# A change to a kernel

A Trainium2 kernel in Tile for eight cores. Each change is traced through the code before it is run; then its result is given, and at the end why.

## The inputs

From the reference program:

~~~python
kernel_name = 'mk_audio_tower_d1_tok_aud1d512_r4_1fe26c'
~~~

The reference program's inputs, by name, type and shape, before any split over the cores:

~~~text
x: bfloat16 [64, 5000]
L0_tok_weight: bfloat16 [16, 5000, 128]
L0_tok_bias: bfloat16 [16, 128]
L0_tok_mask: bfloat16 [5000, 128]
L0_attn_gamma: bfloat16 [128]
L0_attn_w_qkv: bfloat16 [128, 1536]
L0_attn_b_qkv: bfloat16 [1536]
L0_attn_w_a: bfloat16 [128, 512]
L0_attn_b_a: bfloat16 [512]
L0_attn_w_out: bfloat16 [512, 128]
L0_attn_b_out: bfloat16 [128]
L0_ffn_Ws: bfloat16 [128, 8]
L0_ffn_bs: bfloat16 [8]
L0_ffn_W1: bfloat16 [8, 128, 512]
L0_ffn_b1: bfloat16 [8, 512]
L0_ffn_W2: bfloat16 [8, 512, 128]
L0_ffn_b2: bfloat16 [8, 128]
~~~

## The kernel

This version passes the check below.

~~~python
import concourse.bass as bass
import concourse.tile as tile
from concourse import mybir
from concourse.masks import make_identity
BF = mybir.dt.bfloat16
F32 = mybir.dt.float32
U32 = mybir.dt.uint32
ALU = mybir.AluOpType
ACTF = mybir.ActivationFunctionType
PSUM = bass.MemoryType.PSUM
NOSYNC = mybir.DependencyClass.NoSync
ALL = [list(range(8))]
G8 = ("core_a", "core_b", "hbm")
CH = 5
NQ = 125
QA = 112
E = 16
B = 64
T = 128
GROUPS = (2, 2, 2, 2, 2, 2, 1, 1, 1, 1)
SMALL = (("L0_attn_b_qkv", 0, 1536), ("L0_attn_b_a", 1536, 512), ("L0_attn_b_out", 2048, 128),
         ("L0_ffn_bs", 2176, 8), ("L0_attn_gamma", 2184, 128))
BANKS = ((0, 8), (8, 15), (15, 16))
def input_shard_spec():
    return {
        "x": (None, G8),
        "L0_tok_weight": (None, G8, None),
        "L0_tok_mask": (G8, None),
    }
def after(tc, dma, inst, why, cls=mybir.DependencyClass.Sync):
    tc.add_manual_dep(dma.ins, inst.ins.name,
                      mybir.DependencyInfo(cls, mybir.DependencyReason.DATA), reason=why)
def kernel(tc, ins, outs):
    nc = tc.nc
    x, W, mask = ins["x"], ins["L0_tok_weight"], ins["L0_tok_mask"]
    out = outs[0]
    W1, W2 = ins["L0_ffn_W1"], ins["L0_ffn_W2"]
    flat = "p a b -> p (a b)"
    with tc.sbuf_pool(name="sb", bufs=1) as sb, tc.tile_pool(name="ps", bufs=1, space=PSUM) as ps:
        wz = sb.tile([128, 512], BF, name="wz")
        nc.vector.memset(wz[:], 0.0)
        rows = sb.tile([128, 1536 + 512 + 128 + 8 + 128], BF, name="rows")
        nc.vector.memset(rows[:, :1536], 0.0)
        nc.vector.memset(rows[:, 1536:], 0.0)
        tb = sb.tile([128, 128], BF, name="tb")
        nc.vector.memset(tb[:], 0.0)
        onesq = sb.tile([128, 128], BF, name="onesq")
        nc.vector.memset(onesq[:], 1.0)
        nwarm = [0]
        def keep_warm(n, tag):
            if n:
                nwarm[0] += 1
                wp = ps.tile([128, 512], F32, name=f"wp{nwarm[0]}", tag=tag)
                for _ in range(n):
                    nc.tensor.matmul(wp[:], wz[:, :128], wz[:], start=True, stop=True)
        with tc.manual_schedule(engines={mybir.EngineType.PE, mybir.EngineType.DVE, mybir.EngineType.Activation, mybir.EngineType.SP}):
            wv = W[:, :, :].rearrange("e (q c) p -> q e (c p)", c=CH)
            mview = mask[:, :].rearrange("(q c) p -> q (c p)", c=CH)
            wt = sb.tile([128, E, CH * 128], BF, name="wt")
            mk = sb.tile([128, CH * 128], BF, name="mk")
            xs = sb.tile([B, NQ * CH], BF, name="xs")
            nc.scalar.dma_start(out=xs[:], in_=x[:, :])
            nc.sync.dma_start(out=mk[:QA], in_=mview[:QA])
            nc.scalar.dma_start(out=mk[QA:NQ], in_=mview[QA:])
            nc.sync.dma_start(out=wt[:QA, 0:2], in_=wv[:QA, 0:2])
            nc.scalar.dma_start(out=wt[QA:NQ, 0:4], in_=wv[QA:, 0:4])
            nc.sync.dma_start(out=wt[:QA, 2:4], in_=wv[:QA, 2:4])
            nc.scalar.dma_start(out=wt[QA:NQ, 4:], in_=wv[QA:, 4:])
            nc.scalar.preload_act_table_set("natural_log_exp_and_others")
            e0 = 0
            for n in GROUPS:
                if e0 >= 4:
                    nc.sync.dma_start(out=wt[:QA, e0:e0 + n], in_=wv[:QA, e0:e0 + n])
                e0 += n
            wa = sb.tile([128, 512], BF, name="wa")
            nc.sync.dma_start(out=wa[:], in_=ins["L0_attn_w_a"][:, :])
            wqkv = sb.tile([128, 1536], BF, name="wqkv")
            nc.sync.dma_start(out=wqkv[:], in_=ins["L0_attn_w_qkv"][:, :])
            ident = sb.tile([128, 128], BF, name="ident")
            make_identity(nc, ident[:])
            for nm, o, n in SMALL[:2]:
                first = nc.gpsimd.dma_start(out=rows[:1, o:o + n], in_=ins[nm][:].unsqueeze(0))
            sel = sb.tile([128, 8, 8, 2], BF, name="sel")
            for i in range(2):
                after(tc, nc.gpsimd.tensor_copy(out=sel[:, :, :, i], in_=ident[:, i * 8:(i + 1) * 8]
                                                .unsqueeze(2).to_broadcast([128, 8, 8])), first, 'issue order', NOSYNC)
            cen = sb.tile([128, 128], BF, name="cen")
            cen_i = nc.gpsimd.tensor_scalar(out=cen[:], in0=ident[:], scalar1=-1.0 / 128.0, scalar2=None, op0=ALU.add)
            after(tc, cen_i, first, 'issue order', NOSYNC)
            after(tc, nc.gpsimd.dma_start(out=tb[:E], in_=ins["L0_tok_bias"][:, :]), cen_i, 'issue order', NOSYNC)
            for nm, o, n in SMALL[2:]:
                after(tc, nc.gpsimd.dma_start(out=rows[:1, o:o + n], in_=ins[nm][:].unsqueeze(0)), cen_i, 'issue order', NOSYNC)
            off = {nm: o for nm, o, n in SMALL}
            def row(nm, a, n):
                return rows[:, off[nm] + a:off[nm] + a + n]
            wsr = sb.tile([128, 8], BF, name="wsr")
            after(tc, nc.gpsimd.dma_start(out=wsr[:], in_=ins["L0_ffn_Ws"][:, :]), cen_i, 'issue order', NOSYNC)
            b1 = sb.tile([128, 512], BF, name="b1")
            nc.vector.memset(b1[:], 0.0)
            after(tc, nc.gpsimd.dma_start(out=b1[:8], in_=ins["L0_ffn_b1"][:, :]), cen_i, 'issue order', NOSYNC)
            b2 = sb.tile([128, 128], BF, name="b2")
            nc.vector.memset(b2[:], 0.0)
            after(tc, nc.gpsimd.dma_start(out=b2[:8], in_=ins["L0_ffn_b2"][:, :]), cen_i, 'issue order', NOSYNC)
            avg = sb.tile([128, 128], BF, name="avg")
            nc.vector.memset(avg[:], 1.0 / 128.0)
            tri = sb.tile([128, 8, 16], BF, name="tri")
            nc.vector.memset(tri[:], 1.0)
            nc.gpsimd.affine_select(out=tri[:], in_=tri[:], compare_op=ALU.is_ge, fill=0.0, base=0,
                                    pattern=[[16, 8], [1, 16]], channel_multiplier=-1)
            nc.gpsimd.affine_select(out=tri[:], in_=tri[:], compare_op=ALU.is_ge, fill=0.0, base=0,
                                    pattern=[[-16, 8], [0, 16]], channel_multiplier=1)
            cm = sb.tile([128, 32], BF, name="cm")
            trif = tri[:].rearrange(flat)
            for g in range(4):
                r = slice(g * 32, (g + 1) * 32)
                nc.gpsimd.tensor_copy(out=cm[r], in_=trif[r, r])
            ohT = sb.tile([128, 128], BF, name="ohT")
            nc.vector.memset(ohT[:], 0.0)
            ohk = sb.tile([128, 2, 128], BF, name="ohk")
            nc.vector.memset(ohk[:], 0.0)
            io8 = sb.tile([128, 8], F32, name="io8")
            nc.gpsimd.iota(io8[:], pattern=[[1, 8]], base=0, channel_multiplier=0,
                           allow_small_or_imprecise_dtypes=True)
            pk = sb.tile([8, 2], F32, name="pk")
            nc.gpsimd.tensor_tensor(out=pk[:], in0=ident[:8, 0:2], in1=ident[:8, 2:4], op=ALU.add)
            nc.gpsimd.tensor_tensor(out=pk[:], in0=pk[:], in1=ident[:8, 4:6], op=ALU.add)
            nc.gpsimd.tensor_tensor(out=pk[:], in0=pk[:], in1=ident[:8, 6:8], op=ALU.add)
            dia = sb.tile([128, 8, 128], BF, name="dia")
            for e in range(8):
                nc.scalar.activation(out=dia[:, e], in_=ident[:], func=ACTF.Copy, scale=float(e + 1), bias=-1.0)
            keep_warm(6, "b4")
            xtp = ps.tile([128, CH, B], BF, name="xtp", tag="b0")
            xv = xs[:].rearrange("b (q c) -> b c q", c=CH)
            for c in range(CH):
                nc.tensor.transpose(xtp[:NQ, c], xv[:, c], ident[:B, :B])
            xt = sb.tile([128, CH, B], BF, name="xt")
            nc.vector.tensor_copy(out=xt[:NQ], in_=xtp[:NQ])
            keep_warm(5, "b4")
            hp = [ps.tile([128, b - a, B], F32, name=f"hp{i}", tag=t)
                  for i, ((a, b), t) in enumerate(zip(BANKS, ("b1", "b2", "b3")))]
            mine = sb.tile([128, 8, 8, 8, 2], BF, name="mine")
            recv = sb.tile([128, 8 * T], BF, name="recv")
            bt = sb.tile([128, 128], BF, name="bt")
            kp = ps.tile([128, 4, 128], F32, name="kp", tag="b4")
            vp = ps.tile([128, 512], F32, name="vp", tag="b6")
            az0 = ps.tile([128, 256], F32, name="az0", tag="b7")
            qp = ps.tile([128, 4, 128], F32, name="qp", tag="b0")
            def bias_rows(step):
                if step == 2:
                    nc.tensor.matmul(vp[:], onesq[:], row("L0_attn_b_qkv", 1024, 512), start=True, stop=False)
                    for c in range(4):
                        nc.tensor.matmul(kp[:, c], row("L0_attn_b_qkv", 512 + c * 128, 128), onesq[:], start=(c == 0),
                                         stop=False, skip_group_check=True)
                if step == 3:
                    for c in range(4):
                        nc.tensor.matmul(qp[:, c], row("L0_attn_b_qkv", c * 128, 128), onesq[:], start=(c == 0),
                                         stop=False, skip_group_check=True)
                if step == 4:
                    nc.tensor.matmul(az0[:], onesq[:], row("L0_attn_b_a", 0, 256), start=True, stop=False)
                    btp = ps.tile([128, 128], F32, name="btp", tag="b5")
                    nc.tensor.matmul(btp[:], tb[:], sel[:].rearrange("k j b i -> k (j b i)"), start=True, stop=True)
                    nc.scalar.copy(out=bt[:], in_=btp[:])
            e0 = 0
            bk = 0
            for gi, n in enumerate(GROUPS):
                wm = sb.tile([128, n, CH * 128], BF, name=f"wm{gi}")
                nc.vector.tensor_tensor(out=wm[:NQ], in0=wt[:NQ, e0:e0 + n],
                                        in1=mk[:NQ].unsqueeze(1).to_broadcast([NQ, n, CH * 128]), op=ALU.mult)
                for k in range(n):
                    e = e0 + k
                    a, b = BANKS[bk]
                    for c in range(CH):
                        nc.tensor.matmul(hp[bk][:, e - a], wm[:NQ, k, c * 128:(c + 1) * 128], xt[:NQ, c],
                                         start=(e == a and c == 0), stop=(e == b - 1 and c == CH - 1),
                                         skip_group_check=True)
                    if e == b - 1:
                        dst = mine[:, :, a % 8:(b - 1) % 8 + 1, :, a // 8].rearrange("p s j b -> p j s b")
                        src = hp[bk][:].rearrange("p j (s b) -> p j s b", b=8)
                        if bk < 2:
                            nc.scalar.copy(out=dst, in_=src)
                        else:
                            nc.vector.tensor_copy(out=dst, in_=src)
                        bk += 1
                e0 += n
                keep_warm((1, 2, 0, 0, 0, 0, 0, 0, 0, 0)[gi], "b5")
                bias_rows(gi)
            with tc.collective(replica_groups=ALL, shared_outs=[recv[:]], sems=1) as cc:
                (rs,) = cc.sems
                inc = cc.remote_dma_broadcast_einops(recv[:], mine[:].rearrange("p s j b i -> p (s j b i)"), remote_sem=rs,
                                                     rearrange="R p (S t) -> S p (R t)")
                cc.wait_inc(rs, inc, acquire=[recv[:]])
            keep_warm(2, "b2")
            gp = ps.tile([128, 17], F32, name="gp", tag="b2")
            nc.tensor.matmul(gp[:, 0:1], row("L0_attn_gamma", 0, 128), onesq[:, :1], start=True, stop=False,
                             skip_group_check=True)
            nc.tensor.matmul(gp[:, 1:9], onesq[:], row("L0_ffn_bs", 0, 8), start=False, stop=False, skip_group_check=True)
            nc.tensor.matmul(gp[:, 9:17], cen[:], wsr[:], start=False, stop=True, skip_group_check=True)
            gps = sb.tile([128, 17], F32, name="gps")
            nc.scalar.copy(out=gps[:], in_=gp[:])
            gam = gps[:, 0:1]
            bsb = gps[:, 1:9]
            wsc = gps[:, 9:17]
            h = ps.tile([128, 128], F32, name="h", tag="b1")
            hT = ps.tile([128, 128], F32, name="hT", tag="b3")
            nc.tensor.matmul(h[:], onesq[:], row("L0_attn_b_out", 0, 128), start=True, stop=False, skip_group_check=True)
            nc.tensor.matmul(hT[:], row("L0_attn_b_out", 0, 128), onesq[:], start=True, stop=False, skip_group_check=True)
            blocks = [bt[:]] + [recv[:, r * T:(r + 1) * T] for r in range(8)]
            hc = ps.tile([128, 128], F32, name="hc", tag="b5")
            var = ps.tile([128, 128], F32, name="var", tag="b2")
            def residual(bs):
                for i in bs:
                    nc.tensor.matmul(h[:], blocks[i], ident[:], start=False, stop=False, skip_group_check=True)
                    nc.tensor.matmul(hT[:], ident[:], blocks[i], start=False, stop=False, skip_group_check=True)
            for i, blk in enumerate(blocks):
                red = nc.tensor.matmul(hc[:], cen[:], blk, start=(i == 0), stop=(i == 8))
            sq = sb.tile([128, 128], BF, name="sq")
            nc.scalar.activation(out=sq[:], in_=hc[:], func=ACTF.Square)
            gh = sb.tile([128, 128], F32, name="gh")
            nc.vector.tensor_scalar(out=gh[:], in0=hc[:], scalar1=gam, scalar2=None, op0=ALU.mult)
            residual(range(0, 2))
            nc.tensor.matmul(var[:], avg[:], sq[:], start=True, stop=True)
            lv = sb.tile([128, 128], F32, name="lv")
            nc.scalar.activation(out=lv[:], in_=var[:], func=ACTF.Ln, bias=1e-36)
            sbc = sb.tile([128, 128], F32, name="sbc")
            nc.scalar.activation(out=sbc[:], in_=lv[:], func=ACTF.Exp, scale=-0.5)
            xT = sb.tile([128, 128], BF, name="xT")
            jt = "p (j t) -> p j t"
            nc.vector.scalar_tensor_tensor(out=xT[:].rearrange("p (t j) -> p j t", j=8),
                                           in0=sbc[:].rearrange(jt, j=8),
                                           scalar=(1e-5 * 1e-24 / 128.0) ** -0.5, in1=gh[:].rearrange(jt, j=8),
                                           op0=ALU.min, op1=ALU.mult)
            residual(range(2, 9))
            az1 = ps.tile([128, 256], F32, name="az1", tag="b5")
            nc.tensor.matmul(az1[:], onesq[:], row("L0_attn_b_a", 256, 256), start=True, stop=False)
            az = (az0, az1)
            wo = sb.tile([128, 4, 128], BF, name="wo")
            after(tc, nc.sync.dma_start(out=wo[:], in_=ins["L0_attn_w_out"][:, :].rearrange("(c p) d -> p c d", p=128)),
                  red, "behind the exchange")
            w1 = sb.tile([128, 8, 512], BF, name="w1")
            w2 = sb.tile([128, 8, 4, 128], BF, name="w2")
            w1v = W1[:, :, :].rearrange("e d f -> d e f")
            w2v = W2[:, :, :].rearrange("e (p c) d -> p e c d", c=4)
            for i in range(2):
                after(tc, nc.sync.dma_start(out=w1[:, i * 4:(i + 1) * 4], in_=w1v[:, i * 4:(i + 1) * 4]),
                      red, "behind the exchange")
            for i in range(2):
                after(tc, nc.sync.dma_start(out=w2[:, i * 4:(i + 1) * 4], in_=w2v[:, i * 4:(i + 1) * 4]),
                      red, "behind the exchange")
            for i in range(2):
                f = slice(i * 256, (i + 1) * 256)
                nc.tensor.matmul(az[i][:], xT[:], wa[:, f], start=False, stop=True)
            for c in range(4):
                nc.tensor.matmul(kp[:, c], wqkv[:, 512 + c * 128:512 + (c + 1) * 128], xT[:], start=False, stop=(c == 3),
                                 skip_group_check=True)
            for c in range(4):
                nc.tensor.matmul(qp[:, c], wqkv[:, c * 128:(c + 1) * 128], xT[:], start=False, stop=(c == 3),
                                 skip_group_check=True)
            u = sb.tile([128, 512], BF, name="u")
            uc = sb.tile([128, 512], BF, name="uc")
            la = sb.tile([128, 512], BF, name="la")
            L = [ps.tile([128, 2, 128], F32, name=f"L{i}", tag=("b2", "b5")[i]) for i in range(2)]
            qb = sb.tile([128, 4, 128], BF, name="qb")
            ac = sb.tile([128, 4, 128], BF, name="ac")
            ai = sb.tile([128, 4, 128], F32, name="ai")
            qs = sb.tile([128, 4, 128], BF, name="qs")
            ks = sb.tile([128, 4, 128], BF, name="ks")
            vs = sb.tile([128, 512], BF, name="vs")
            for i in range(2):
                f = slice(i * 256, (i + 1) * 256)
                nc.scalar.activation(out=u[:, f], in_=az[i][:], func=ACTF.Exp, scale=-1.0)
                nc.vector.tensor_scalar(out=uc[:, f], in0=u[:, f], scalar1=1e10 - 1.0, scalar2=None, op0=ALU.min)
            for i in range(2):
                f = slice(i * 256, (i + 1) * 256)
                nc.scalar.activation(out=la[:, f], in_=uc[:, f], func=ACTF.Ln, bias=1.0)
                for c in (2 * i, 2 * i + 1):
                    nc.tensor.matmul(L[i][:, c % 2], la[:, c * 128:(c + 1) * 128], trif, start=(c % 2 == 0),
                                     stop=(c % 2 == 1), skip_group_check=True)
            nc.vector.tensor_scalar(out=qb[:], in0=qp[:], scalar1=0.125, scalar2=None, op0=ALU.mult)
            nc.tensor.matmul(vp[:], xT[:], wqkv[:, 1024:1536], start=False, stop=True)
            for i in range(2):
                s = slice(2 * i, 2 * i + 2)
                nc.scalar.activation(out=ai[:, s], in_=L[i][:], func=ACTF.Exp)
                nc.vector.scalar_tensor_tensor(out=ks[:, s], in0=ai[:, s], scalar=1e8, in1=kp[:, s],
                                               op0=ALU.min, op1=ALU.mult)
                nc.scalar.activation(out=ac[:, s], in_=L[i][:], func=ACTF.Exp, scale=-1.0)
                nc.vector.tensor_tensor(out=qs[:, s], in0=qb[:, s], in1=ac[:, s], op=ALU.mult)
            nc.scalar.copy(out=vs[:], in_=vp[:])
            cmv = cm[:].unsqueeze(1).to_broadcast([128, 2, 32])
            keep_warm(3, "b0")
            at = [sb.tile([128, 4, 32], BF, name=f"at{par}") for par in range(2)]
            grp = [slice(g * 32, (g + 1) * 32) for g in range(4)]
            for i in range(2):
                cc_ = slice(2 * i, 2 * i + 2)
                sc_ = [ps.tile([128, 2, 32], F32, name=f"s{i}{par}", tag=(("b7", "b0"), ("b2", "b5"))[i][par])
                       for par in range(2)]
                for c in (2 * i, 2 * i + 1):
                    for tk in grp:
                        for par in range(2):
                            lo = par * 64
                            nc.tensor.matmul(sc_[par][tk, c % 2], ks[lo:lo + 64, c, tk], qs[lo:lo + 64, c, tk],
                                             start=True, stop=True, tile_position=(lo, tk.start))
                for par in range(2):
                    nc.vector.tensor_tensor(out=at[par][:, cc_], in0=sc_[par][:], in1=cmv, op=ALU.mult)
            os_ = sb.tile([128, 4, 128], BF, name="os_")
            op_ = [ps.tile([128, 4, 32], F32, name=f"op{g}", tag=("b4", "b7", "b0", "b6")[g]) for g in range(4)]
            for i in range(2):
                for c in (2 * i, 2 * i + 1):
                    for par in range(2):
                        hd = 2 * c + par
                        for g, tk in enumerate(grp):
                            nc.tensor.matmul(op_[g][par * 64:(par + 1) * 64, c], vs[tk, hd * 64:(hd + 1) * 64],
                                             at[par][tk, c], start=True, stop=True, tile_position=(tk.start, par * 64))
            for g, tk in enumerate(grp):
                dst = os_[:].rearrange("p c (j t) -> p c t j", j=8)[:, :, g * 4:(g + 1) * 4]
                src = op_[g][:].rearrange("p c (t j) -> p c t j", j=8)
                if g % 2 == 0:
                    nc.scalar.copy(out=dst, in_=src)
                else:
                    nc.vector.tensor_copy(out=dst, in_=src)
            keep_warm(1, "b2")
            for c in range(4):
                nc.tensor.matmul(h[:], os_[:, c], wo[:, c], start=False, stop=(c == 3), skip_group_check=True)
            for c in range(4):
                nc.tensor.matmul(hT[:], wo[:, c], os_[:, c], start=False, stop=(c == 3), skip_group_check=True)
            st2 = sb.tile([128, 6], F32, name="st2")
            mv2 = sb.tile([128, 2], F32, name="mv2")
            nc.vector.bn_stats(out=st2[:], in_=h[:])
            nc.vector.bn_aggr(out=mv2[:], in_=st2[:])
            ln2 = sb.tile([128, 1], F32, name="ln2")
            rs2 = sb.tile([128, 1], F32, name="rs2")
            hh = sb.tile([128, 128], F32, name="hh")
            nc.scalar.copy(out=hh[:], in_=hT[:])
            nc.scalar.activation(out=ln2[:], in_=mv2[:, 1:2], func=ACTF.Ln, bias=1e-5)
            nc.scalar.activation(out=rs2[:], in_=ln2[:], func=ACTF.Exp, scale=-0.5)
            keep_warm(2, "b2")
            rl = ps.tile([128, 8], F32, name="rl", tag="b5")
            nc.tensor.matmul(rl[:], hh[:], wsc, start=True, stop=True)
            lgs = sb.tile([128, 8], F32, name="lgs")
            nc.vector.scalar_tensor_tensor(out=lgs[:], in0=rl[:], scalar=rs2[:], in1=bsb, op0=ALU.mult, op1=ALU.add)
            m8 = sb.tile([128, 8], F32, name="m8")
            nc.vector.max(out=m8[:], in_=lgs[:])
            i8 = sb.tile([128, 8], U32, name="i8")
            nc.vector.max_index(out=i8[:], in_max=m8[:], in_values=lgs[:])
            idf = sb.tile([128, 1], F32, name="idf")
            nc.vector.tensor_copy(out=idf[:], in_=i8[:, 0:1])
            nmr = sb.tile([128, 1], F32, name="nmr")
            nc.gpsimd.tensor_scalar(out=nmr[:], in0=mv2[:, 0:1], scalar1=rs2[:], scalar2=-1.0, op0=ALU.mult, op1=ALU.mult)
            x2 = sb.tile([128, 128], BF, name="x2")
            nc.scalar.activation(out=x2[:], in_=h[:], func=ACTF.Identity, scale=rs2[:], bias=nmr[:])
            ngm = sb.tile([128, 1], F32, name="ngm")
            nc.gpsimd.tensor_scalar(out=ngm[:], in0=m8[:, 0:1], scalar1=-1.0, scalar2=None, op0=ALU.mult)
            ex = sb.tile([128, 8], F32, name="ex")
            ssum = sb.tile([128, 1], F32, name="ssum")
            nc.scalar.activation(out=ex[:], in_=lgs[:], func=ACTF.Exp, bias=ngm[:], accum_out=ssum[:])
            keep_warm(4, "b6")
            D = sb.tile([128, 8, 128], BF, name="D")
            xm = sb.tile([128, 8, 128], BF, name="xm")
            xmps = []
            for i in range(4):
                ee = slice(i * 2, (i + 1) * 2)
                nc.vector.tensor_scalar(out=D[:, ee], in0=dia[:, ee], scalar1=idf[:], scalar2=None, op0=ALU.is_equal)
                xmp = ps.tile([128, 256], F32, name=f"xmp{i}", tag=f"b{(7, 2, 0, 4)[i]}")
                nc.tensor.matmul(xmp[:], x2[:], D[:, ee].rearrange(flat), start=True, stop=True)
                xmps.append(xmp)
            ohb = sb.tile([128, 8], BF, name="ohb")
            nc.gpsimd.tensor_scalar(out=ohb[:], in0=io8[:], scalar1=idf[:], scalar2=None, op0=ALU.is_equal)
            ohp = ps.tile([8, 128], BF, name="ohp", tag="b4")
            for i in (0, 1, 2, 3):
                ee = slice(i * 2, (i + 1) * 2)
                if i < 2:
                    nc.scalar.copy(out=xm[:, ee].rearrange(flat), in_=xmps[i][:])
                else:
                    nc.vector.tensor_copy(out=xm[:, ee].rearrange(flat), in_=xmps[i][:])
            nc.scalar.preload_act_table(ACTF.Gelu)
            zs = [ps.tile([128, 128], F32, name=f"z{c}", tag=f"b{(6, 3, 7, 2)[c]}") for c in range(4)]
            gts = []
            def up(c, es):
                for e in es:
                    nc.tensor.matmul(zs[c][:], w1[:, e, bass.ds(c, 128, step=4)], xm[:, e], start=(e == 0), stop=False,
                                     skip_group_check=True)
            for c in range(4):
                up(c, (0, 1))
            Dq = sb.tile([128, 4, 128], BF, name="Dq")
            Dp = D[:].rearrange("p (q k) t -> p k q t", k=2)
            nc.vector.tensor_tensor(out=Dq[:], in0=Dp[:, 0], in1=Dp[:, 1], op=ALU.add)
            obp = ps.tile([128, 4, 128], F32, name="obp", tag="b5")
            for c in range(4):
                up(c, (2, 3))
            nc.tensor.transpose(ohp[:], ohb[:], ident[:])
            nc.vector.tensor_copy(out=ohT[:8], in_=ohp[:])
            for k in range(2):
                nc.vector.tensor_scalar(out=ohk[:8, k], in0=ohT[:8], scalar1=pk[:, k:k + 1], scalar2=None, op0=ALU.mult)
            nc.tensor.matmul(obp[:], onesq[:], Dq[:].rearrange(flat), start=True, stop=True)
            obc = sb.tile([128, 4, 128], BF, name="obc")
            nc.scalar.copy(out=obc[:], in_=obp[:])
            pm = sb.tile([128, 1], F32, name="pm")
            nc.vector.reciprocal(out=pm[:], in_=ssum[:])
            pp = sb.tile([128, 2], F32, name="pp")
            ohv = ohb[:].rearrange("p (q k) -> p k q", k=2)
            nc.vector.tensor_reduce(out=pp[:], in_=ohv, axis=mybir.AxisListType.X, op=ALU.add)
            nc.vector.tensor_scalar(out=pp[:], in0=pp[:], scalar1=pm[:], scalar2=None, op0=ALU.mult)
            h2s = sb.tile([128, 128], F32, name="h2s")
            nc.scalar.copy(out=h2s[:], in_=h[:])
            for c in range(4):
                up(c, range(4, 8))
                nc.tensor.matmul(zs[c][:], b1[:, bass.ds(c, 128, step=4)], ohT[:], start=False, stop=True,
                                 skip_group_check=True)
                gt_ = sb.tile([128, 128], BF, name=f"g{c}")
                nc.scalar.activation(out=gt_[:], in_=zs[c][:], func=ACTF.Gelu)
                gm = sb.tile([128, 4, 128], BF, name=f"gm{c}")
                nc.vector.tensor_tensor(out=gm[:], in0=obc[:], in1=gt_[:].unsqueeze(1).to_broadcast([128, 4, 128]),
                                        op=ALU.mult)
                gts.append(gm)
            y = [ps.tile([128, 128], F32, name=f"y{k}", tag=("b0", "b4")[k]) for k in range(2)]
            for k in range(2):
                nc.tensor.matmul(y[k][:], ohk[:, k], b2[:], start=True, stop=False)
            for k, c in ((0, 0), (1, 0), (0, 1), (1, 1), (0, 2), (0, 3), (1, 2), (1, 3)):
                for q in range(4):
                    nc.tensor.matmul(y[k][:], gts[c][:, q], w2[:, 2 * q + k, c], start=False, stop=(c == 3 and q == 3))
            ya = sb.tile([128, 128], F32, name="ya")
            nc.vector.scalar_tensor_tensor(out=ya[:], in0=y[0][:], scalar=pp[:, 0:1], in1=h2s[:], op0=ALU.mult, op1=ALU.add)
            fin = sb.tile([128, 128], BF, name="fin")
            nc.vector.scalar_tensor_tensor(out=fin[:], in0=y[1][:], scalar=pp[:, 1:2], in1=ya[:], op0=ALU.mult, op1=ALU.add)
            allr = [sb.tile([128, 512], BF, name=f"allr{i}") for i in range(2)]
            with tc.collective(replica_groups=ALL, shared_outs=[a[:] for a in allr], sems=2) as cc:
                incs = [cc.remote_dma_broadcast_einops(allr[i][:], fin[i * 64:(i + 1) * 64], remote_sem=cc.sems[i],
                                                       repeat="R (b a) p -> S (R a) (b p)", sizes={"b": 4})
                        for i in range(2)]
                for i in range(2):
                    cc.wait_inc(cc.sems[i], incs[i], acquire=[allr[i][:]])
            ov = out[:, :, :].rearrange("b e p -> (b e p)").rearrange("(q i f) -> i q f", q=128, i=2)
            for i in range(2):
                nc.sync.dma_start(out=ov[i], in_=allr[i][:])
~~~

## The check

Each version is built for the chip and then run in the instruction-level simulator with its race detector on. The run must end, and the outputs must be finite and agree with the reference within bounds. A version can fail by a data race, a semaphore race, a deadlock, NaN or inf, wrong values, a read of memory that it has not written, or a refusal by the build. The simulator fills memory that was never written with NaN and refuses most reads of bytes that still belong to an earlier tile. Tile gives a tile its slot at its first write; tiles of one tag take their slots in the order in which the code first writes them, while other ready work may be reordered; a deadlock over slots is found when the kernel is built.

## Change 1, to the kernel above

~~~diff
--- before.py
+++ after.py
@@ -285,38 +285,34 @@
                 nc.scalar.activation(out=ac[:, s], in_=L[i][:], func=ACTF.Exp, scale=-1.0)
                 nc.vector.tensor_tensor(out=qs[:, s], in0=qb[:, s], in1=ac[:, s], op=ALU.mult)
             nc.scalar.copy(out=vs[:], in_=vp[:])
-            cmv = cm[:].unsqueeze(1).to_broadcast([128, 2, 32])
+            cmv = cm[:].unsqueeze(1).unsqueeze(1).to_broadcast([128, 2, 2, 32])
             keep_warm(3, "b0")
-            at = [sb.tile([128, 4, 32], BF, name=f"at{par}") for par in range(2)]
+            at = sb.tile([128, 2, 4, 32], BF, name="at")
             grp = [slice(g * 32, (g + 1) * 32) for g in range(4)]
             for i in range(2):
                 cc_ = slice(2 * i, 2 * i + 2)
-                sc_ = [ps.tile([128, 2, 32], F32, name=f"s{i}{par}", tag=(("b7", "b0"), ("b2", "b5"))[i][par])
-                       for par in range(2)]
+                sc_ = ps.tile([128, 2, 2, 32], F32, name=f"s{i}", tag=("b7", "b2")[i])
                 for c in (2 * i, 2 * i + 1):
                     for tk in grp:
                         for par in range(2):
                             lo = par * 64
-                            nc.tensor.matmul(sc_[par][tk, c % 2], ks[lo:lo + 64, c, tk], qs[lo:lo + 64, c, tk],
-                                             start=True, stop=True, tile_position=(lo, tk.start))
+                            nc.tensor.matmul(sc_[tk, par, c % 2], ks[lo:lo + 64, c, tk], qs[lo:lo + 64, c, tk],
+                                             start=True, stop=True, tile_position=(lo, tk.start), skip_group_check=True)
+                nc.vector.tensor_tensor(out=at[:, :, cc_], in0=sc_[:], in1=cmv, op=ALU.mult)
+            os_ = sb.tile([128, 4, 128], BF, name="os_")
+            oi = (ps.tile([128, 2, 128], F32, name="op0", tag="b4"), ps.tile([128, 128], F32, name="op1", tag="b5"),
+                  ps.tile([128, 128], F32, name="op2", tag="b0"))
+            op_ = (oi[0][:, 0], oi[0][:, 1], oi[1][:], oi[2][:])
+            for c in range(4):
                 for par in range(2):
-                    nc.vector.tensor_tensor(out=at[par][:, cc_], in0=sc_[par][:], in1=cmv, op=ALU.mult)
-            os_ = sb.tile([128, 4, 128], BF, name="os_")
-            op_ = [ps.tile([128, 4, 32], F32, name=f"op{g}", tag=("b4", "b7", "b0", "b6")[g]) for g in range(4)]
-            for i in range(2):
-                for c in (2 * i, 2 * i + 1):
-                    for par in range(2):
-                        hd = 2 * c + par
-                        for g, tk in enumerate(grp):
-                            nc.tensor.matmul(op_[g][par * 64:(par + 1) * 64, c], vs[tk, hd * 64:(hd + 1) * 64],
-                                             at[par][tk, c], start=True, stop=True, tile_position=(tk.start, par * 64))
-            for g, tk in enumerate(grp):
-                dst = os_[:].rearrange("p c (j t) -> p c t j", j=8)[:, :, g * 4:(g + 1) * 4]
-                src = op_[g][:].rearrange("p c (t j) -> p c t j", j=8)
-                if g % 2 == 0:
-                    nc.scalar.copy(out=dst, in_=src)
-                else:
-                    nc.vector.tensor_copy(out=dst, in_=src)
+                    hd = 2 * c + par
+                    for g, tk in enumerate(grp):
+                        nc.tensor.matmul(op_[c][par * 64:(par + 1) * 64, tk], vs[tk, hd * 64:(hd + 1) * 64],
+                                         at[tk, par, c], start=True, stop=True, tile_position=(tk.start, par * 64),
+                                         skip_group_check=True)
+            nc.scalar.copy(out=os_[:, :2].rearrange("p c (j t) -> p c t j", j=8), in_=oi[0][:].rearrange("p c (t j) -> p c t j", j=8))
+            nc.scalar.copy(out=os_[:, 2].rearrange("p (j t) -> p t j", j=8), in_=oi[1][:].rearrange("p (t j) -> p t j", j=8))
+            nc.vector.tensor_copy(out=os_[:, 3].rearrange("p (j t) -> p t j", j=8), in_=oi[2][:].rearrange("p (t j) -> p t j", j=8))
             keep_warm(1, "b2")
             for c in range(4):
                 nc.tensor.matmul(h[:], os_[:, c], wo[:, c], start=False, stop=(c == 3), skip_group_check=True)
~~~

### Trace

1. The diff, in order.
 - `cmv` becomes a [128, 2, 2, 32] broadcast of `cm`.
 - `at` becomes one SBUF tile [128, 2, 4, 32] BF instead of two [128, 4, 32] tiles.
 - `sc_` becomes one PSUM tile [128, 2, 2, 32] F32 per `i`, tags b7 then b2. Before, each `par` had its own tile, tags (b7, b0) and (b2, b5).
 - The score matmul writes `sc_[tk, par, c % 2]` with `skip_group_check=True`. One VectorE multiply per `i` replaces two.
 - `op_` goes from four tiles indexed by `g` (b4, b7, b0, b6) to three tiles (b4, b5, b0), viewed as four slices indexed by `c`.
 - The value matmul writes `op_[c][par*64:..., tk]`, and its loop over `i` and `c` becomes a loop over `c`.
 - Three evacuation copies replace four. No semaphore or DMA changes.

2. Shapes of the mask multiply. `sc_` is 2·2·32 = 128 fp32 per partition, 512 bytes, so it fits one 2 KiB bank. `at[:, :, cc_]` is [128, 2, 2, 32], which matches `sc_[:]` and `cmv`. The `at` pattern is a step of 128 over `par`, then 64 contiguous elements. Only one input is in PSUM, and `cm` is in SBUF. The output is bf16 in SBUF. These operands are legal.

3. Are all score bytes written before that multiply? For i=0, c runs over 0, 1, tk over the four quadrants and par over 0, 1. That is 16 matmuls, each writing 32 partitions × 32 columns: 128 partitions × (par, c%2) = 4 column blocks. For i=1, c=2, 3 gives c%2 = 0, 1 and covers the same shape in the other tile. Nothing is left unwritten.

4. Value indexing. At c=0, par=0, tk=0:32, the output is partitions 0:64, columns 0:32 of `oi[0][:, 0]`. The stationary operand is `vs[0:32, 0:64]` and the moving operand is `at[0:32, 0, 0]`. A middle trip, c=2, par=1, tk=64:96, has hd=5: partitions 64:128, columns 64:96 of `oi[1]`, from `vs[64:96, 320:384]` and `at[64:96, 1, 2]`. The last, c=3, par=1, tk=96:128, has hd=7 and fills the end of `oi[2]`. Each head pairs with the same scores as before, and all 128 columns of each `c` are covered.

5. Evacuation. Before, group g held 32 columns read as (t j) with t=4 and j=8, stored into t positions 4g to 4g+3. Now 128 columns are read as (t j) with t=16, j=8 and stored as (j t). Column g·32 + t'·8 + j gives t = 4g + t', so the mapping is identical. `oi[0]` covers c=0, 1, `oi[1]` c=2 and `oi[2]` c=3, all of `os_`. ScalarE and VectorE read PSUM and write SBUF, which is allowed.

6. Do the start flags lose a partial sum? Each new matmul has `start=True, stop=True` and is a complete product over its own contraction (64 rows for scores, 32 for values). The Trainium skill's PSUM page states that `first_mm` clears bits over the bank and quadrants but leaves the data. No later matmul accumulates into any of these regions, so the cleared bits cost nothing, even with two `c` slices in `oi[0]`'s one bank.

7. Tags and slots. b7: `az0` is read by the Exp into `u` before `s0` is written. b2: `L0` is read by its two Exps, then `s1`. b5: `L1` is read likewise, then `op1`, then `rl`. b4: `kp` is read into `ks`, then `op0`. b0: `qp`, then the warm tile, then `op2`. b6: `vp` is read into `vs`, and its next tile is the later warm one. Each release depends on work written earlier, and none waits on the new tile that follows it. No slot cycle appears.

8. Which row tiles share a bank in the scores? The matmul has `tile_position=(lo, tk.start)` with `lo = par * 64`. Trip 1 (c=0, tk=0:32, par=0) is row tile 0, column tile 0, and writes partitions 0:32, columns 0:32 of the bank. Trip 2 (par=1) is row tile 64, column tile 0, and writes partitions 0:32, columns 64:96 of the same bank. Both are the same bank × quadrant, next to each other in PE order. Before the change they went to tiles of different tags, hence different banks.

9. Does anything order trips 1 and 2? The Trainium skill's TensorE page says matmuls of different row groups run concurrently, with starts about 4 ns apart. They complete in program order, but that does not stop them overlapping. The PSUM page says different row tiles cannot access one bank at once, that software must synchronise them, and that two such writes into one bank × quadrant raise `PSUM_COLLISION`. Could Tile add a wait? Two TensorE instructions in one tensor get queue order only, and row tiles are the named exception, where the cure named is to give each its own PSUM tile. The disjoint columns do not help, since the hazard is per bank. No printed wait separates them: the only waits are on `ks`, `qs` and slots.

10. The value loop repeats this. For c=0, par=0 the four `tk` have row tiles 0, 32, 64, 96 and one column position 0, and all write partitions 0:64 of `oi[0]`'s bank. Before, `op_[g]` gave each row tile g its own bank, with par as column tile. At c=3, par=1 the four still share `oi[2]`'s bank. So 4 row tiles collide per (c, par), eight times over.

11. Could the sharing be harmless because the operands make the PE serialise? The score stationary is 64 × 32 and the next one targets the other row group, the case described as overlapping. Nothing in the code forces a drain between them. The suspicion stays open as a fault rather than closing.

12. Weighing: shapes, indices, coverage, flags and slots all hold, so wrong values, NaN, hang and refusal have no support. The first fault met is the score loop at i=0, trips 1 and 2: two unordered PE writes from row tiles 0 and 64 into one bank and quadrant. The value loop would be second. The forecast is a reported PSUM bank conflict, the remaining doubt being whether the race detector models row tiles.

Verdict before the run: it fails with a data race (chance of passing: 17 in 100).

### Result

The version failed with a data race.

~~~text
concourse.bass_interp.WorkerRaceCondition: Worker process crashed during simulation: 1 (exit code 1), 2 (exit code 1), 3 (exit code 1), 4 (exit code 1), 5 (exit code 1), 6 (exit code 1), 7 (exit code 1), 8 (exit code 1)
Worker 1 raised bass_rust.PsumBankConflict: PSUM bank conflict (core 0): PE WRITE(s0_455) and the earlier PE WRITE(s0_455) both use PSUM bank 6, partitions 0-31, and nothing orders them: the earlier instruction is PE instruction #330 and engine PE is only synchronized with PE instructions through #316. PSUM collision: two Tensor Engine matmuls from different row tiles (stationary operands at SBUF partitions 0 and 64, tiling mode 64x32) write the same PSUM bank quadrant (partitions 0-31 and 0-31) without ordering. The PE array runs different row tiles of one tiling mode concurrently; on trn2 th [cut]
Prior Instruction I-456 :  PE Matmult wait:S[DVE_88]>=30 out=[dt.float32@s0_455_set:[[128, 32], [1, 32]]] in=[dt.bfloat16@qs_426_set:[[512, 64], [1, 32]], dt.bfloat16@ks_427_set:[[512, 64], [1, 32]]] start_tensor_calc=True stop_tensor_calc=True tile_size=(64, 32) tile_position=(0, 0) ldweights=False  layer=timed_kernel
Current Instruction I-457 :  PE Matmult out=[dt.float32@s0_455_set+64:[[128, 32], [1, 32]]] in=[dt.bfloat16@qs_426_set+32768:[[512, 64], [1, 32]], dt.bfloat16@ks_427_set+32768:[[512, 64], [1, 32]]] start_tensor_calc=True stop_tensor_calc=True tile_size=(64, 32) tile_position=(64, 0) ldweights=False  layer=timed_kernel
Prior Instruction Traceback:
File "kernel.py", line 299, in kernel
nc.tensor.matmul(sc_[tk, par, c % 2], ks[lo:lo + 64, c, tk], qs[lo:lo + 64, c, tk],
Current Instruction Traceback:
File "kernel.py", line 299, in t
~~~

## Trying a fix

Steps 8 to 10 found this: I-456 and I-457 are step 8's trips 1 and 2, row tiles 0 and 64 into bank 6, partitions 0-31. The repair gives each `par` its own score bank and makes each value product one full-row contraction against block-diagonal `at`, curing step 10 too.

~~~diff
--- before.py
+++ after.py
@@ -110,9 +110,5 @@
             nc.gpsimd.affine_select(out=tri[:], in_=tri[:], compare_op=ALU.is_ge, fill=0.0, base=0,
                                     pattern=[[-16, 8], [0, 16]], channel_multiplier=1)
-            cm = sb.tile([128, 32], BF, name="cm")
             trif = tri[:].rearrange(flat)
-            for g in range(4):
-                r = slice(g * 32, (g + 1) * 32)
-                nc.gpsimd.tensor_copy(out=cm[r], in_=trif[r, r])
             ohT = sb.tile([128, 128], BF, name="ohT")
             nc.vector.memset(ohT[:], 0.0)
@@ -286,18 +282,15 @@
                 nc.vector.tensor_tensor(out=qs[:, s], in0=qb[:, s], in1=ac[:, s], op=ALU.mult)
             nc.scalar.copy(out=vs[:], in_=vp[:])
-            cmv = cm[:].unsqueeze(1).unsqueeze(1).to_broadcast([128, 2, 2, 32])
+            cmv = trif.unsqueeze(1).to_broadcast([128, 4, 128])
             keep_warm(3, "b0")
-            at = sb.tile([128, 2, 4, 32], BF, name="at")
-            grp = [slice(g * 32, (g + 1) * 32) for g in range(4)]
-            for i in range(2):
-                cc_ = slice(2 * i, 2 * i + 2)
-                sc_ = ps.tile([128, 2, 2, 32], F32, name=f"s{i}", tag=("b7", "b2")[i])
-                for c in (2 * i, 2 * i + 1):
-                    for tk in grp:
-                        for par in range(2):
-                            lo = par * 64
-                            nc.tensor.matmul(sc_[tk, par, c % 2], ks[lo:lo + 64, c, tk], qs[lo:lo + 64, c, tk],
-                                             start=True, stop=True, tile_position=(lo, tk.start), skip_group_check=True)
-                nc.vector.tensor_tensor(out=at[:, :, cc_], in0=sc_[:], in1=cmv, op=ALU.mult)
+            at = sb.tile([128, 2, 4, 128], BF, name="at")
+            sc_ = [ps.tile([128, 4, 128], F32, name=f"s{par}", tag=("b7", "b0")[par]) for par in range(2)]
+            for c in range(4):
+                for par in range(2):
+                    lo = par * 64
+                    nc.tensor.matmul(sc_[par][:, c], ks[lo:lo + 64, c], qs[lo:lo + 64, c],
+                                     start=True, stop=True, tile_position=(lo, 0), skip_group_check=True)
+            for par in range(2):
+                nc.vector.tensor_tensor(out=at[:, par], in0=sc_[par][:], in1=cmv, op=ALU.mult)
             os_ = sb.tile([128, 4, 128], BF, name="os_")
             oi = (ps.tile([128, 2, 128], F32, name="op0", tag="b4"), ps.tile([128, 128], F32, name="op1", tag="b5"),
@@ -307,8 +300,7 @@
                 for par in range(2):
                     hd = 2 * c + par
-                    for g, tk in enumerate(grp):
-                        nc.tensor.matmul(op_[c][par * 64:(par + 1) * 64, tk], vs[tk, hd * 64:(hd + 1) * 64],
-                                         at[tk, par, c], start=True, stop=True, tile_position=(tk.start, par * 64),
-                                         skip_group_check=True)
+                    nc.tensor.matmul(op_[c][par * 64:(par + 1) * 64], vs[:, hd * 64:(hd + 1) * 64],
+                                     at[:, par, c], start=True, stop=True, tile_position=(0, par * 64),
+                                     skip_group_check=True)
             nc.scalar.copy(out=os_[:, :2].rearrange("p c (j t) -> p c t j", j=8), in_=oi[0][:].rearrange("p c (t j) -> p c t j", j=8))
             nc.scalar.copy(out=os_[:, 2].rearrange("p (j t) -> p t j", j=8), in_=oi[1][:].rearrange("p (t j) -> p t j", j=8))
~~~

Score row tiles 0 and 64 now use b7 and b0; value matmuls all use row position 0. Each score tile is 4·128 fp32, exactly 2 KiB. `trif` zeroes every product outside the 16-token blocks, and `ks` is capped, so those products stay finite. `op2` reuses b0 after the second multiply, with no slot cycle. The main risk is acceptance of the 64 × 128 and 128 × 64 tile positions; it looks small. Chance of passing: 87 in 100.

The patched version passed the check.

The pass confirms that the separate score banks and the full-row value products are accepted together and agree with the reference; the score part and the value part of the patch were not run apart, and the patched version was not run on a chip. The patch cures the fault. It keeps one `at` tile, two multiplies and three evacuations, but gives up the 32-row value tiles and the split of the scores by `i`: the first multiply now needs scores from all four `c`.

## Why change 1 failed

The deciding rule comes from the skill's PSUM page and the message alike: different row tiles of one tiling mode run concurrently and may not write one bank quadrant unordered. Before the change, a score tile per `par` and an `op_` tile per `g`, each under its own tag, kept the row tiles in separate banks. A chip would be harmed: that page measured such writes raising error 1004 at four or more fp32 columns per matmul, and these have 32.

The trace in hindsight. The forecast was right, by the true cause. Steps 8 and 9 decided it. Step 10's count holds, four row tiles for each of eight (c, par) pairs, though no run reported that conflict by itself; the patched version has no such row tiles, since each value product contracts over all 128 rows. The doubt in step 12, whether the detector models row tiles, is settled: it does. Step 11 left open whether the PE might serialise the pair; the message reports it as unordered. Step 7's account of slots was not contradicted, since the build got as far as simulation.

To carry over. When PSUM tiles are merged under matmuls that use `tile_position`, check that matmuls from different row tiles do not write one bank quadrant with nothing ordering them. Separate banks are the simple way to ensure this; disjoint columns of one bank quadrant do not separate them.
